# Rebalancing the early trips: ScalarE's share of the scaling, context load and quantisation order, and the order of VectorE's work in the main group loop

A Trainium2 kernel in raw Bass, reviewed for correctness before it was run.

## The reference

~~~python
import numpy as np
import jax
import jax.numpy as jnp
def _softmax(x, axis=-1):
    return jax.nn.softmax(x, axis=axis)
def _gelu(x):
    return jax.nn.gelu(x, approximate=True)
def _silu(x):
    return jax.nn.silu(x)
def _sigmoid(x):
    return jax.nn.sigmoid(x)
def _layernorm(x, axis=-1, eps=1e-05):
    m = jnp.mean(x, axis=axis, keepdims=True)
    v = jnp.var(x, axis=axis, keepdims=True)
    return (x - m) / jnp.sqrt(v + eps)
def _scatter_add(tgt, idx, src, axis=0):
    return tgt.at[idx].add(src)
def _segment_sum(src, seg, n):
    return jax.ops.segment_sum(src, seg, n)
kernel_name = 'mk_flamingo_gated_d1_seqx_r8_660eb1'
def setup_inputs(seed: int=0):
    np.random.seed(seed)
    _w = jnp.asarray
    def _rec_inputs():
        import jax
        import jax.numpy as jnp
        _rk = jax.random.key(seed)
        x = -0.000125 + 0.9999 * jax.random.normal(jax.random.fold_in(_rk, 1), (2, 256, 512), jnp.float32)
        _lenS = 256 - jax.random.randint(jax.random.fold_in(_rk, 7), (2,), 0, max(1, 256 // 4) + 1, jnp.int32)
        _lenS2 = 512 - jax.random.randint(jax.random.fold_in(_rk, 8), (2,), 0, max(1, 512 // 4) + 1, jnp.int32)
        _ctx_4096P = jax.random.normal(jax.random.fold_in(_rk, 11), (2, 16, 512), jnp.float32)
        _ctx_4096c = jax.random.dirichlet(jax.random.fold_in(_rk, 511), 0.3 * jnp.ones((16,), jnp.float32), (2, 512))
        _ctx_4096t = jnp.einsum('bsk,bkd->bsd', _ctx_4096c, _ctx_4096P)
        _ctx_4096t = _ctx_4096t * jax.lax.rsqrt(jnp.mean(jnp.square(_ctx_4096t)) + 1e-12) * 0.953939
        ctx_4096 = -5.72187e-05 + 0.999849 * (_ctx_4096t + 0.3 * jax.random.normal(jax.random.fold_in(_rk, 611), (2, 512, 512), jnp.float32))
        _g = jax.random.normal(jax.random.fold_in(_rk, 9001), (2, 1), jnp.float32)
        _g = jnp.sign(_g) * jnp.maximum(jnp.abs(_g), 1.0) + (_g == 0) * 1.0
        g_xattn = _g[0]
        g_ffn = _g[1]
        return (x, ctx_4096, g_xattn, g_ffn)
    x, ctx_4096, g_xattn, g_ffn = _rec_inputs()
    def _L0_xattn_setup():
        import jax, jax.numpy as jnp
        import numpy as np
        QMIN = 0.0
        QMAX = 255.0
        def fake_quant(x, scale, zp):
            s = scale.reshape(())
            z = zp.reshape(())
            q = jnp.clip(jnp.round(x / s + z), QMIN, QMAX)
            return (q - z) * s
        key = jax.random.key(seed)
        k1, k2 = jax.random.split(key)
        B, M, K, N = (4, 256, 512, 512)
        x1 = jax.random.normal(k1, (B, M, K), dtype=jnp.float32)
        x2 = jax.random.normal(k2, (B, K, N), dtype=jnp.float32)
        x1_scale = jnp.full((1,), 8.0 / 255.0, dtype=jnp.float32)
        x1_zp = jnp.full((1,), 128.0, dtype=jnp.float32)
        x2_scale = jnp.full((1,), 8.0 / 255.0, dtype=jnp.float32)
        x2_zp = jnp.full((1,), 128.0, dtype=jnp.float32)
        return {'x1': x1, 'x2': x2, 'x1_scale': x1_scale, 'x1_zp': x1_zp, 'x2_scale': x2_scale, 'x2_zp': x2_zp}
    _L0_xattn_all = _L0_xattn_setup()
    _L0_xattn_in = {k: v for k, v in _L0_xattn_all.items() if k in ('x1_scale', 'x1_zp', 'x2_scale', 'x2_zp')}
    del _L0_xattn_all
    def _L0_ffn_setup():
        import jax, jax.numpy as jnp
        import numpy as np
        FP8_MAX = 448.0
        CHUNK = 128
        def _quant_dequant_fp8(x):
            M, K = x.shape
            C = K // CHUNK
            xr = x.reshape(M, C, CHUNK)
            amax = jnp.max(jnp.abs(xr), axis=-1, keepdims=True)
            scale = jnp.maximum(amax, 0.0001) / FP8_MAX
            q = (xr / scale).astype(jnp.float8_e4m3fn)
            deq = q.astype(jnp.float32) * scale
            return deq.reshape(M, K)
        key = jax.random.key(seed)
        k0, k1, k2, k3, k4 = jax.random.split(key, 5)
        B, L, H, I = (2, 512, 512, 1792)
        X0 = jax.random.normal(k0, (B, L, H), dtype=jnp.float32)
        W0 = (jax.random.normal(k1, (I, H), dtype=jnp.float32) * 0.02).astype(jnp.bfloat16)
        bias0 = (jax.random.normal(k2, (I,), dtype=jnp.float32) * 0.02).astype(jnp.bfloat16)
        W1 = (jax.random.normal(k3, (H, I), dtype=jnp.float32) * 0.02).astype(jnp.bfloat16)
        bias1 = (jax.random.normal(k4, (H,), dtype=jnp.float32) * 0.02).astype(jnp.bfloat16)
        return {'X0': X0, 'W0': W0, 'bias0': bias0, 'W1': W1, 'bias1': bias1}
    _L0_ffn_all = _L0_ffn_setup()
    _L0_ffn_in = {k: v for k, v in _L0_ffn_all.items() if k in ('W0', 'bias0', 'W1', 'bias1')}
    del _L0_ffn_all
    return {'x': x, 'ctx_4096': ctx_4096, 'g_xattn': g_xattn, 'g_ffn': g_ffn, 'L0_xattn_x1_scale': _L0_xattn_in['x1_scale'], 'L0_xattn_x1_zp': _L0_xattn_in['x1_zp'], 'L0_xattn_x2_scale': _L0_xattn_in['x2_scale'], 'L0_xattn_x2_zp': _L0_xattn_in['x2_zp'], 'L0_ffn_W0': _L0_ffn_in['W0'], 'L0_ffn_bias0': _L0_ffn_in['bias0'], 'L0_ffn_W1': _L0_ffn_in['W1'], 'L0_ffn_bias1': _L0_ffn_in['bias1']}
def reference(x, ctx_4096, g_xattn, g_ffn, L0_xattn_x1_scale, L0_xattn_x1_zp, L0_xattn_x2_scale, L0_xattn_x2_zp, L0_ffn_W0, L0_ffn_bias0, L0_ffn_W1, L0_ffn_bias1):
    import jax
    import jax.numpy as jnp
    def _L0_xattn_ref(x1, x2, x1_scale, x1_zp, x2_scale, x2_zp):
        import jax, jax.numpy as jnp
        import numpy as np
        QMIN = 0.0
        QMAX = 255.0
        def fake_quant(x, scale, zp):
            s = scale.reshape(())
            z = zp.reshape(())
            q = jnp.clip(jnp.round(x / s + z), QMIN, QMAX)
            return (q - z) * s
        q1 = fake_quant(x1, x1_scale, x1_zp)
        q2 = fake_quant(x2, x2_scale, x2_zp)
        return jnp.matmul(q1, q2)
    def _L0_ffn_ref(X0, W0, bias0, W1, bias1):
        import jax, jax.numpy as jnp
        import numpy as np
        FP8_MAX = 448.0
        CHUNK = 128
        def _quant_dequant_fp8(x):
            M, K = x.shape
            C = K // CHUNK
            xr = x.reshape(M, C, CHUNK)
            amax = jnp.max(jnp.abs(xr), axis=-1, keepdims=True)
            scale = jnp.maximum(amax, 0.0001) / FP8_MAX
            q = (xr / scale).astype(jnp.float8_e4m3fn)
            deq = q.astype(jnp.float32) * scale
            return deq.reshape(M, K)
        B, L, H = X0.shape
        compute_dtype = W0.dtype
        X = X0.astype(compute_dtype).astype(jnp.float32).reshape(-1, H)
        W0d = _quant_dequant_fp8(W0.astype(jnp.float32))
        W1d = _quant_dequant_fp8(W1.astype(jnp.float32))
        Xd = _quant_dequant_fp8(X)
        D = Xd @ W0d.T + bias0.astype(jnp.float32)
        D = jax.nn.gelu(D, approximate=False)
        D = D.astype(compute_dtype).astype(jnp.float32)
        Dd = _quant_dequant_fp8(D)
        E = Dd @ W1d.T + bias1.astype(jnp.float32)
        return E.astype(compute_dtype).reshape(B, L, H)
    x = x + jnp.tanh(g_xattn[0]) * _L0_xattn_ref(_layernorm(x, axis=-1), ctx_4096, L0_xattn_x1_scale, L0_xattn_x1_zp, L0_xattn_x2_scale, L0_xattn_x2_zp)
    x = x + jnp.tanh(g_ffn[0]) * _L0_ffn_ref(_layernorm(x, axis=-1), L0_ffn_W0, L0_ffn_bias0, L0_ffn_W1, L0_ffn_bias1)
    return x
_drawn_inputs = setup_inputs
def setup_inputs(seed=0):
    import zlib
    import numpy as np
    out = dict(_drawn_inputs(seed))
    spreads = {}
    factors = {'L0_ffn_W0': 4.362, 'L0_ffn_bias0': 8.0, 'L0_ffn_W1': 4.159, 'L0_ffn_bias1': 48.32}
    for name, (base, spread) in spreads.items():
        noise = np.random.default_rng([zlib.crc32(name.encode()), seed]).standard_normal(out[name].shape)
        drawn = base * np.exp(spread * noise) if base else spread * noise
        out[name] = jnp.asarray(drawn.astype(out[name].dtype))
    for name, factor in factors.items():
        out[name] = (out[name] * factor).astype(out[name].dtype)
    return out
~~~

## The kernel before

This version passed the check below.

~~~python
from contextlib import ExitStack
import concourse.bass as bass
from concourse import mybir
ALU = mybir.AluOpType
ACT = mybir.ActivationFunctionType
AX = mybir.AxisListType
F32 = mybir.dt.float32
F32R = mybir.dt.float32r
BF16 = mybir.dt.bfloat16
U16 = mybir.dt.uint16
U8 = mybir.dt.uint8
I32 = mybir.dt.int32
P = 128
FP8_MAX = 448.0
AMAX_FLOOR = 1e-4
LN_EPS = 1e-5
ROOT_MAGIC = 0x5F3759DF
ROOT_STEPS = 12
UNIT = 4
BUFS = 4
YBUFS = 3
DIAGS = 6
W1_BEFORE_X = 3
SHARES = [0, 0, 0, 0, 0, 3, 3, 3, 3, 3, 3, 3, 3, 3, 3, 3, 3, 3, 3, 3, 3, 3, 3, 3, 3]
def plan(HC, IC, TT):
    half = (IC + 1) // 2 // UNIT * UNIT + (UNIT if (IC + 1) // 2 % UNIT else 0)
    parts = [(0, half), (half, IC - half)]
    w0 = [("w0", k, 0, 2 * HC) for k in range(IC // 2)]
    xg = [("x", k, 0, 2 * HC) for k in range(TT // 2)]
    w1 = [("w1", h, c, n) for h in range(HC) for c, n in parts]
    dg = [("d", i, c, n) for i in range(TT) for c, n in parts]
    groups = w0 + w1[:W1_BEFORE_X] + xg + w1[W1_BEFORE_X:] + dg
    units = []
    for kind, k, c0, n in groups:
        if kind in ("w0", "x"):
            units.append([(kind, 2 * k + r, 0, HC) for r in range(2)])
        else:
            units.append([(kind, k, c, min(UNIT, c0 + n - c)) for c in range(c0, c0 + n, UNIT)])
    return groups, units
def gated_ffn(nc, x, ctx_in, g_xattn, g_ffn, s1, z1, s2, z2, W0, bias0, W1, bias1, out):
    B, S, H = x.shape
    K = ctx_in.shape[1]
    I = W0.shape[0]
    TOK = B * S
    TT = TOK // P
    TB = S // P
    HC = H // P
    IC = I // P
    KC = K // P
    assert K == H and KC == UNIT and HC == UNIT and IC % 2 == 0 and TT % 2 == 0
    groups, units = plan(HC, IC, TT)
    G = len(groups)
    first_unit = [sum(len(u) for u in units[:g]) for g in range(G + 1)]
    X0 = next(g for g in range(G) if groups[g][0] == "x")
    D0 = next(g for g in range(G) if groups[g][0] == "d")
    XEND = X0 + TT // 2
    QW = 2 * UNIT
    INV = 1.0 / (FP8_MAX * FP8_MAX)
    COLS = [(c, min(UNIT, IC - c)) for c in range(0, IC, UNIT)]
    JOBS = [(i, c, w) for i in range(TT) for c, w in COLS]
    slots = list(range(XEND, D0))
    jobs_at = {g: [n for n in range(len(JOBS)) if n * len(slots) // len(JOBS) == g - XEND] for g in slots}
    ATT_AT = {2 + i: i for i in range(TT)}
    X1_AT = {4 + i: i for i in range(TT)}
    ROOT_AT = {4 + 1: (0, 0), 4 + 2: (0, 8), 4 + 3: (2, 0), 4 + 4: (2, 8)}
    NORM_AT = {6 + i: i for i in range(TT)}
    MOVE_AT = {n: n for n in range(TT)}
    CTX_AT = {0 + n: n for n in range(2 * B)}
    assert 4 + TT - 2 <= X0 + TT // 2 - 3
    ACT_CHUNKS = [SHARES[g] for g in range(G)]
    with ExitStack() as ctx:
        def sb(name, shape, dt):
            return ctx.enter_context(nc.sbuf_tensor(name, shape, dt))
        def sem(name):
            return ctx.enter_context(nc.semaphore(name))
        xs = sb("xs", [P, TT, H], F32)
        cs = sb("cs", [P, B, KC, H], F32)
        w0s = sb("w0s", [P, IC, H], BF16)
        w1s = sb("w1s", [P, HC, I], BF16)
        b0s = sb("b0s", [1, I], BF16)
        b1s = sb("b1s", [1, H], BF16)
        prow = sb("prow", [1, 6], F32)
        ones = sb("ones", [1, P], F32)
        ident = sb("ident", [P, P], F32)
        scale_row = sb("scale_row", [1, P], BF16)
        pc = sb("pc", [P, 6], F32)
        S1, Z1, S2, Z2, GX, GF = [pc[:, n:n + 1] for n in range(6)]
        rs = sb("rs", [P, 2], F32)
        nz = sb("nz", [P, 2], F32)
        th = sb("th", [P, 2], F32)
        ss12 = sb("ss12", [P, 1], F32)
        att_gain = sb("att_gain", [P, 1], F32)
        stats = sb("stats", [P, TT, nc.vector.BN_STATS_DIM], F32)
        mv = sb("mv", [P, TT, nc.vector.BN_AGGR_DIM], F32)
        ve = sb("ve", [P, TT], F32)
        vh = sb("vh", [P, TT], F32)
        rr = sb("rr", [P, TT], F32)
        rstd = sb("rstd", [P, TT], F32)
        nmr = sb("nmr", [P, TT], F32)
        qx_scale = sb("qx_scale", [P, TT], F32)
        qx_mean = sb("qx_mean", [P, TT], F32)
        qx_bias = sb("qx_bias", [P, TT], F32)
        ln = sb("ln", [P, TT, H], F32)
        lq = sb("lq", [P, TT, H], U8)
        cq = sb("cq", [P, B, KC, H], U8)
        q1t = sb("q1t", [P, KC, TOK], F32)
        xb = sb("xb", [P, TT, H], BF16)
        am = sb("am", [P, BUFS, QW], F32)
        amf = sb("amf", [P, BUFS, QW], F32)
        qr = sb("qr", [P, BUFS, QW], F32)
        yy = sb("yy", [P, YBUFS, QW * P], F32)
        mag = sb("mag", [P, BUFS, QW * P], BF16)
        tt = sb("tt", [P, BUFS, QW * P], BF16)
        diag = sb("diag", [P, DIAGS, UNIT, P], BF16)
        w0t = sb("w0t", [P, HC, I], F32R)
        xt = sb("xt", [P, HC, TOK], F32R)
        w1t = sb("w1t", [P, IC, H], F32R)
        dt_ = sb("dt_", [P, 2, IC, P], F32R)
        dact = w0s[:, :, :].rearrange("p t h -> p (t h)")[:, 0:TT * I].rearrange("p (i n) -> p i n", i=TT)
        assert TT * I <= IC * H
        eb = sb("eb", [P, 2, H], BF16)
        tbank = ctx.enter_context(nc.psum_tensor("tbank", [P, 2, 512], F32))
        abank = ctx.enter_context(nc.psum_tensor("abank", [P, 2, 512], F32))
        fbank = ctx.enter_context(nc.psum_tensor("fbank", [P, 2, 512], F32))
        ebank = ctx.enter_context(nc.psum_tensor("ebank", [P, 2, 512], F32))
        FBANKS = [fbank[:, 0, :], fbank[:, 1, :], abank[:, 0, :], abank[:, 1, :]]
        x_in = [sem(f"x_in{b}") for b in range(B)]
        ctx_sem = [sem(f"ctx_sem{b}") for b in range(B)]
        w0_in = [sem(f"w0_in{n}") for n in range(IC // 2)]
        w1_in = [sem(f"w1_in{h}") for h in range(HC)]
        bias_in = sem("bias_in")
        par_in = sem("par_in")
        const_ready = sem("const_ready")
        ident_step = sem("ident_step")
        par_bc = sem("par_bc")
        par_ready = sem("par_ready")
        tanh_ready = sem("tanh_ready")
        dve_step = sem("dve_step")
        qx_ready = sem("qx_ready")
        norm_ready = sem("norm_ready")
        lq_step = sem("lq_step")
        fq_ready = sem("fq_ready")
        cq_step = sem("cq_step")
        cq_ready = sem("cq_ready")
        q1_tr = sem("q1_tr")
        q1_ready = sem("q1_ready")
        att_done = sem("att_done")
        x1_ready = sem("x1_ready")
        xb_ready = sem("xb_ready")
        amax_ready = sem("amax_ready")
        scale_ready = sem("scale_ready")
        y_dve = sem("y_dve")
        y_act = sem("y_act")
        exp_ready = sem("exp_ready")
        t_ready = sem("t_ready")
        diag_ready = sem("diag_ready")
        tr_done = sem("tr_done")
        op_ready = sem("op_ready")
        f1_done = sem("f1_done")
        d_ready = sem("d_ready")
        f2_done = sem("f2_done")
        e_ready = sem("e_ready")
        res_ready = sem("res_ready")
        out_sem = sem("out_sem")
        x_d = x.rearrange("b (t p) h -> p (b t) h", p=P)
        ctx_d = ctx_in.rearrange("b (c p) n -> p b c n", p=P)
        w0_d = W0.rearrange("(t p) h -> p t h", p=P)
        w1_d = W1.rearrange("(t p) i -> p t i", p=P)
        out_d = out.rearrange("b (t p) h -> p (b t) h", p=P)
        def source(g):
            kind, k, c0, n = groups[g]
            if kind == "w0":
                return w0s[:, 2 * k:2 * k + 2, :].rearrange("p t h -> p (t h)")
            if kind == "x":
                return xb[:, 2 * k:2 * k + 2, :].rearrange("p t h -> p (t h)")
            return (w1s if kind == "w1" else dact)[:, k, c0 * P:(c0 + n) * P]
        def acts(g):
            return sum(n > 0 for n in ACT_CHUNKS[:g + 1])
        def wait_y_free(eng, g):
            if g >= YBUFS:
                eng.wait_ge(t_ready, first_unit[g - YBUFS + 1])
        def wait_mag_free(eng, g):
            if g >= BUFS:
                eng.wait_ge(tr_done, first_unit[g - BUFS + 1])
        block = ctx.enter_context(nc.Block())
        @block.sync
        def _(sp):
            sp.dma_start(w0s[:, 0:2, :], w0_d[:, 0:2, :]).then_inc(w0_in[0], 16)
            for b in range(B):
                sp.dma_start(xs[:, b * TB:(b + 1) * TB, :], x_d[:, b * TB:(b + 1) * TB, :]).then_inc(x_in[b], 16)
            for n, v in enumerate((s1, z1, s2, z2, g_xattn, g_ffn)):
                sp.dma_start(prow[:, n:n + 1], v.rearrange("(a n) -> a n", a=1)).then_inc(par_in, 16)
            for n in range(1, IC // 2):
                sp.dma_start(w0s[:, 2 * n:2 * n + 2, :], w0_d[:, 2 * n:2 * n + 2, :]).then_inc(w0_in[n], 16)
                if n <= B:
                    sp.dma_start(cs[:, n - 1], ctx_d[:, n - 1]).then_inc(ctx_sem[n - 1], 16)
            for h in range(HC):
                sp.dma_start(w1s[:, h, :], w1_d[:, h, :]).then_inc(w1_in[h], 16)
            sp.dma_start(b0s[:, :], bias0.rearrange("(a n) -> a n", a=1)).then_inc(bias_in, 16)
            sp.dma_start(b1s[:, :], bias1.rearrange("(a n) -> a n", a=1)).then_inc(bias_in, 16)
            for i in range(TT):
                sp.wait_ge(res_ready, i + 1)
                sp.dma_start(out_d[:, i, :], xs[:, i, :]).then_inc(out_sem, 16)
            sp.wait_ge(out_sem, 16 * TT)
        @block.gpsimd
        def _(pool):
            pool.memset(ones[:, :], 1.0).then_inc(const_ready, 1)
            pool.memset(scale_row[:, :], FP8_MAX * FP8_MAX).then_inc(const_ready, 1)
            pool.memset(ident[:, :], 0.0).then_inc(ident_step, 1)
            pool.wait_ge(ident_step, 1)
            pool.affine_select(out=ident[:, :], in_=ident[:, :], compare_op=ALU.not_equal, fill=1.0, base=0,
                               pattern=[[-1, P]], channel_multiplier=1).then_inc(const_ready, 1)
            def diagonals(g):
                pool.wait_ge(amax_ready, g + 1)
                c = 0
                for j, (_, _, _, w) in enumerate(units[g]):
                    u = first_unit[g] + j
                    if u >= DIAGS:
                        pool.wait_ge(tr_done, u - DIAGS + 1)
                    src = amf[:, g % BUFS, c:c + w].unsqueeze(2).broadcast_to((P, w, P))
                    pool.affine_select(out=diag[:, u % DIAGS, 0:w, :], in_=src, compare_op=ALU.is_equal, fill=0.0,
                                       base=0, pattern=[[0, w], [-1, P]], channel_multiplier=1).then_inc(diag_ready, 1)
                    c += w
            for g in range(G):
                diagonals(g)
        @block.vector
        def _(dve):
            steps = [0]
            def mark(ins):
                steps[0] += 1
                ins.then_inc(dve_step, 1)
                return steps[0]
            def chain(ins):
                dve.wait_ge(dve_step, mark(ins))
            def moments(i):
                chain(dve.bn_stats(stats[:, i, :], xs[:, i, :]))
                return mark(dve.bn_aggr(mv[:, i, :], stats[:, i, :]))
            root_at = [0]
            def root_step(tiles, n):
                a, h, r, y = ve[:, tiles], vh[:, tiles], rstd[:, tiles], rr[:, tiles]
                dve.wait_ge(dve_step, root_at[0])
                if n == 0:
                    ins = dve.tensor_scalar(a, mv[:, tiles, 1], LN_EPS, None, ALU.add)
                elif n == 1:
                    ins = dve.tensor_scalar(r.bitcast(I32), a.bitcast(I32), -0.5, float(ROOT_MAGIC), ALU.mult, ALU.add)
                elif n == 2:
                    ins = dve.tensor_scalar(h, a, -0.5, None, ALU.mult)
                elif n % 3 == 0:
                    ins = dve.tensor_tensor(y, r, r, ALU.mult)
                elif n % 3 == 1:
                    ins = dve.tensor_tensor(y, y, h, ALU.mult)
                else:
                    ins = dve.scalar_tensor_tensor(out=r, in0=y, scalar=1.5, in1=r, op0=ALU.add, op1=ALU.mult)
                root_at[0] = mark(ins)
            def minus_mean(tiles):
                dve.wait_ge(dve_step, root_at[0])
                dve.scalar_tensor_tensor(out=nmr[:, tiles], in0=mv[:, tiles, 0], scalar=-1.0, in1=rstd[:, tiles],
                                         op0=ALU.mult, op1=ALU.mult).then_inc(norm_ready, 1)
            def between(g, n):
                if g in ROOT_AT:
                    first_tile, n0 = ROOT_AT[g]
                    tiles = slice(first_tile, first_tile + 2)
                    if n0 + n < ROOT_STEPS:
                        root_step(tiles, n0 + n)
                    elif n0 + n == ROOT_STEPS:
                        minus_mean(tiles)
            at_amax = {}
            def amax(g):
                kind, k, c0, n = groups[g]
                if kind == "w0":
                    dve.wait_ge(w0_in[k], 16)
                elif kind == "x":
                    dve.wait_ge(xb_ready, 2 * k + 2)
                elif kind == "w1":
                    dve.wait_ge(w1_in[k], 16)
                else:
                    done = [m for m, (i, c, w) in enumerate(JOBS) if i == k and c < c0 + n][-1] + 1
                    dve.wait_ge(d_ready, done)
                at_amax[g] = mark(dve.tensor_reduce(am[:, g % BUFS, 0:n], source(g).rearrange("p (c e) -> p c e", e=P),
                                                    AX.X, ALU.max, apply_absolute_value=True))
            def floor_amax(g):
                n = groups[g][3]
                if g >= BUFS:
                    dve.wait_ge(diag_ready, first_unit[g - BUFS + 1])
                dve.wait_ge(dve_step, at_amax[g])
                dve.tensor_scalar(amf[:, g % BUFS, 0:n], am[:, g % BUFS, 0:n], AMAX_FLOOR, None,
                                  ALU.max).then_inc(amax_ready, 1)
            def invert(g):
                n = groups[g][3]
                dve.wait_ge(amax_ready, g + 1)
                dve.reciprocal(qr[:, g % BUFS, 0:n], amf[:, g % BUFS, 0:n]).then_inc(scale_ready, 1)
            def divide(g):
                n = groups[g][3] - ACT_CHUNKS[g]
                wait_y_free(dve, g)
                dve.wait_ge(scale_ready, g + 1)
                r = qr[:, g % BUFS, 0:n].unsqueeze(2).broadcast_to((P, n, P))
                dve.tensor_tensor(yy[:, g % YBUFS, 0:n * P].rearrange("p (c e) -> p c e", e=P),
                                  source(g)[:, 0:n * P].rearrange("p (c e) -> p c e", e=P), r,
                                  ALU.mult).then_inc(y_dve, 1)
            def mask(g):
                bits = mag[:, g % BUFS, 0:groups[g][3] * P].bitcast(U16)
                dve.wait_ge(exp_ready, g + 1)
                return mark(dve.tensor_scalar(bits, bits, 0x7F80, 0x8040, ALU.bitwise_and, ALU.bitwise_or))
            def floor(g, at):
                m = mag[:, g % BUFS, 0:groups[g][3] * P]
                dve.wait_ge(dve_step, at)
                return mark(dve.tensor_scalar(m, m, -24.0 * 2.0 ** -6, None, ALU.min))
            def add_up(g, at):
                if ACT_CHUNKS[g]:
                    dve.wait_ge(y_act, acts(g))
                wait_mag_free(dve, g)
                dve.wait_ge(dve_step, at)
                c = 0
                for j, (_, _, _, w) in enumerate(units[g]):
                    cols = slice(c * P, (c + w) * P)
                    dve.scalar_tensor_tensor(out=tt[:, g % BUFS, cols], in0=yy[:, g % YBUFS, cols], scalar=FP8_MAX,
                                             in1=mag[:, g % BUFS, cols], op0=ALU.mult,
                                             op1=ALU.subtract).then_inc(t_ready, 1)
                    c += w
                    between(g, 6 + j)
            def finish(i):
                dve.wait_ge(e_ready, i + 1)
                dve.scalar_tensor_tensor(out=xs[:, i, :], in0=eb[:, i % 2, :], scalar=th[:, 1:2], in1=xs[:, i, :],
                                         op0=ALU.mult, op1=ALU.add).then_inc(res_ready, 1)
            amax(0)
            floor_amax(0)
            invert(0)
            divide(0)
            for i in range(TT):
                dve.wait_ge(x_in[i // TB], 16)
                at = moments(i)
            dve.wait_ge(par_bc, 1)
            chain(dve.tensor_copy(pc[:, :], ebank[:, 0, 0:6]))
            dve.tensor_scalar(nz[:, 0:1], Z1, -1.0, None, ALU.mult)
            dve.tensor_scalar(nz[:, 1:2], Z2, -1.0, None, ALU.mult)
            at_rs = mark(dve.reciprocal(rs[:, 0:1], S1))
            dve.reciprocal(rs[:, 1:2], S2)
            dve.tensor_tensor(ss12[:, :], S1, S2, ALU.mult).then_inc(par_ready, 1)
            root_at[0] = at
            for n in range(ROOT_STEPS):
                root_step(slice(0, TT), n)
            dve.wait_ge(dve_step, root_at[0])
            dve.wait_ge(dve_step, at_rs)
            chain(dve.tensor_scalar(qx_scale[:, :], rstd[:, :], rs[:, 0:1], None, ALU.mult))
            chain(dve.tensor_tensor(qx_mean[:, :], mv[:, :, 0], qx_scale[:, :], ALU.mult))
            dve.tensor_scalar(qx_bias[:, :], qx_mean[:, :], -1.0, Z1, ALU.mult, ALU.add).then_inc(qx_ready, 1)
            amax(1)
            floor_amax(1)
            invert(1)
            for g in range(G):
                if g == 4:
                    dve.wait_ge(tanh_ready, 1)
                    dve.wait_ge(par_ready, 1)
                    chain(dve.tensor_tensor(att_gain[:, :], th[:, 0:1], ss12[:, :], ALU.mult))
                if g in X1_AT:
                    i = X1_AT[g]
                    dve.wait_ge(att_done, i + 1)
                    dve.scalar_tensor_tensor(out=xs[:, i, :], in0=FBANKS[i], scalar=att_gain[:, 0:1], in1=xs[:, i, :],
                                             op0=ALU.mult, op1=ALU.add).then_inc(x1_ready, 1)
                    dve.wait_ge(x1_ready, i + 1)
                    root_at[0] = moments(i)
                if g + 1 < G:
                    divide(g + 1)
                between(g, 0)
                if g + 2 < G:
                    amax(g + 2)
                between(g, 1)
                at = mask(g)
                between(g, 2)
                if g + 2 < G:
                    floor_amax(g + 2)
                between(g, 3)
                at = floor(g, at)
                between(g, 4)
                if g + 2 < G:
                    invert(g + 2)
                between(g, 5)
                add_up(g, at)
                if g >= D0 + 4 and (g - D0) % 2 == 0:
                    finish((g - D0) // 2 - 2)
            for i in range((G - 1 - D0) // 2 - 1, TT):
                finish(i)
        @block.scalar
        def _(act):
            def quant_x(i):
                act.wait_ge(qx_ready, 1)
                act.activation(lq[:, i, :], xs[:, i, :], ACT.Identity, scale=qx_scale[:, i:i + 1],
                               bias=qx_bias[:, i:i + 1]).then_inc(lq_step, 1)
            def lift_x(i):
                act.wait_ge(lq_step, i + 1)
                act.activation(ln[:, i, :], lq[:, i, :], ACT.Identity, bias=nz[:, 0:1]).then_inc(fq_ready, 1)
            def quant_ctx(n):
                b, c = n // 2, n % 2 * (KC // 2)
                part = slice(c, c + KC // 2)
                act.wait_ge(ctx_sem[b], 16)
                act.activation(cq[:, b, part], cs[:, b, part], ACT.Identity, scale=rs[:, 1:2], bias=Z2).then_inc(cq_step, 1)
                act.wait_ge(cq_step, n + 1)
                act.activation(cs[:, b, part], cq[:, b, part], ACT.Identity, bias=nz[:, 1:2]).then_inc(cq_ready, 1)
            def move_q1(i):
                act.wait_ge(q1_tr, i + 1)
                act.activation(q1t[:, :, i * P:(i + 1) * P], FBANKS[i].rearrange("p (c t) -> p c t", c=KC),
                               ACT.Copy).then_inc(q1_ready, 1)
            def normalise(i):
                act.wait_ge(norm_ready, i // 2 + 1)
                act.activation(xb[:, i, :], xs[:, i, :], ACT.Identity, scale=rstd[:, i:i + 1],
                               bias=nmr[:, i:i + 1]).then_inc(xb_ready, 1)
            def divide(g):
                n = groups[g][3]
                act.wait_ge(scale_ready, g + 1)
                wait_y_free(act, g)
                src = source(g)
                for c in range(n - ACT_CHUNKS[g], n):
                    ins = act.activation(yy[:, g % YBUFS, c * P:(c + 1) * P], src[:, c * P:(c + 1) * P], ACT.Copy,
                                         scale=qr[:, g % BUFS, c:c + 1])
                ins.then_inc(y_act, 1)
            def exponent(g):
                n = groups[g][3] * P
                if ACT_CHUNKS[g]:
                    act.wait_ge(y_act, acts(g))
                act.wait_ge(y_dve, g + 1)
                wait_mag_free(act, g)
                act.activation(mag[:, g % BUFS, 0:n], yy[:, g % YBUFS, 0:n], ACT.Copy,
                               scale=16.0 * FP8_MAX).then_inc(exp_ready, 1)
            def move(g):
                for j, (kind, k, c, w) in enumerate(units[g]):
                    u = first_unit[g] + j
                    act.wait_ge(tr_done, u + 1)
                    src = tbank[:, u % 2, 0:w * P].rearrange("p (c t) -> p c t", c=w)
                    if kind == "w0":
                        dst = w0t[:, :, k * P:(k + 1) * P]
                    elif kind == "x":
                        dst = xt[:, :, k * P:(k + 1) * P]
                    elif kind == "w1":
                        dst = w1t[:, c:c + w, k * P:(k + 1) * P]
                    else:
                        if k >= 2:
                            act.wait_ge(f2_done, k - 1)
                        dst = dt_[:, k % 2, c:c + w, :]
                    act.activation(dst, src, ACT.Copy).then_inc(op_ready, 1)
            def gelu(n):
                i, c, w = JOBS[n]
                act.wait_ge(f1_done, n + 1)
                act.activation(dact[:, i, c * P:(c + w) * P], FBANKS[n % 4][:, 0:w * P], ACT.Gelu,
                               scale=INV).then_inc(d_ready, 1)
            def second(i):
                act.wait_ge(f2_done, i + 1)
                if i >= 2:
                    act.wait_ge(res_ready, i - 1)
                act.activation(eb[:, i % 2, :], ebank[:, i % 2, :], ACT.Copy, scale=INV).then_inc(e_ready, 1)
            if ACT_CHUNKS[0]:
                divide(0)
            exponent(0)
            act.wait_ge(par_ready, 1)
            act.activation(th[:, :], pc[:, 4:6], ACT.Tanh).then_inc(tanh_ready, 1)
            for i in range(TT):
                quant_x(i)
                if i:
                    lift_x(i - 1)
            lift_x(TT - 1)
            for g in range(G + 1):
                if g + 1 < G:
                    if ACT_CHUNKS[g + 1]:
                        divide(g + 1)
                    exponent(g + 1)
                if g >= 1:
                    move(g - 1)
                    for n in jobs_at.get(g - 1, ()):
                        gelu(n)
                if g in MOVE_AT:
                    move_q1(MOVE_AT[g])
                if g in CTX_AT:
                    quant_ctx(CTX_AT[g])
                if g in NORM_AT:
                    normalise(NORM_AT[g])
                if g >= D0 + 3 and (g - D0) % 2 == 1:
                    second((g - D0) // 2 - 1)
            for i in range((G - D0 - 1) // 2, TT):
                second(i)
        @block.tensor
        def _(pe):
            pe.wait_ge(par_in, 6 * 16)
            pe.wait_ge(const_ready, 3)
            pe.matmul(ebank[:, 0, 0:6], ones[:, :], prow[:, :], start=True, stop=True).then_inc(par_bc, 1)
            def turn_q1(i):
                pe.wait_ge(fq_ready, i + 1)
                for c in range(KC):
                    last = pe.transpose(FBANKS[i][:, c * P:(c + 1) * P], ln[:, i, c * P:(c + 1) * P], ident[:, :])
                last.then_inc(q1_tr, 1)
            def attend(i):
                pe.wait_ge(q1_ready, i + 1)
                pe.wait_ge(cq_ready, 2 * (i // TB) + 2)
                for c in range(KC):
                    last = pe.matmul(FBANKS[i], q1t[:, c, i * P:(i + 1) * P], cs[:, i // TB, c, :],
                                     start=(c == 0), stop=(c == KC - 1))
                last.then_inc(att_done, 1)
            def turn(g):
                q = g % BUFS
                c0 = 0
                for j, (_, _, _, w) in enumerate(units[g]):
                    u = first_unit[g] + j
                    pe.wait_ge(t_ready, u + 1)
                    pe.wait_ge(diag_ready, u + 1)
                    if u >= 2:
                        pe.wait_ge(op_ready, u - 1)
                    for c in range(w):
                        dst = tbank[:, u % 2, c * P:(c + 1) * P]
                        cols = slice((c0 + c) * P, (c0 + c + 1) * P)
                        pe.matmul(dst, tt[:, q, cols], diag[:, u % DIAGS, c, :], start=True, stop=False)
                        last = pe.matmul(dst, mag[:, q, cols], diag[:, u % DIAGS, c, :], start=False, stop=True)
                    last.then_inc(tr_done, 1)
                    c0 += w
            def first(n):
                i, c0, w = JOBS[n]
                if n < 4:
                    pe.wait_ge(x1_ready, n + 1)
                else:
                    pe.wait_ge(d_ready, n - 3)
                bank = FBANKS[n % 4][:, 0:w * P]
                pe.matmul(bank, scale_row[:, :], b0s[:, c0 * P:(c0 + w) * P], start=True, stop=False)
                for c in range(HC):
                    last = pe.matmul(bank, xt[:, c, i * P:(i + 1) * P], w0t[:, c, c0 * P:(c0 + w) * P],
                                     start=False, stop=(c == HC - 1))
                last.then_inc(f1_done, 1)
            def second(g):
                _, i, c0, n = groups[g]
                bank = ebank[:, i % 2, :]
                if c0 == 0:
                    if i >= 2:
                        pe.wait_ge(e_ready, i - 1)
                    pe.matmul(bank, scale_row[:, :], b1s[:, :], start=True, stop=False)
                for j, (_, _, c1, w) in enumerate(units[g]):
                    pe.wait_ge(op_ready, first_unit[g] + j + 1)
                    for c in range(c1, c1 + w):
                        last = pe.matmul(bank, dt_[:, i % 2, c, :], w1t[:, c, :], start=False, stop=(c == IC - 1))
                if c0 + n == IC:
                    last.then_inc(f2_done, 1)
            for i in range(TT):
                turn_q1(i)
            for g in range(G):
                turn(g)
                if g in ATT_AT:
                    attend(ATT_AT[g])
                if g == XEND:
                    pe.wait_ge(bias_in, 2 * 16)
                    pe.wait_ge(op_ready, first_unit[XEND])
                for n in jobs_at.get(g, ()):
                    first(n)
                if g > D0:
                    second(g - 1)
            second(G - 1)
_INS = ['x', 'ctx_4096', 'g_xattn', 'g_ffn', 'L0_xattn_x1_scale', 'L0_xattn_x1_zp', 'L0_xattn_x2_scale',
        'L0_xattn_x2_zp', 'L0_ffn_W0', 'L0_ffn_bias0', 'L0_ffn_W1', 'L0_ffn_bias1']
def kernel(**inputs):
    import numpy as _np
    import concourse.bacc as _bacc
    from concourse import mybir as _mybir
    from concourse.bass_utils import run_bass_kernel_spmd as _run
    nc = _bacc.Bacc("TRN2", target_bir_lowering=False, num_devices=1)
    arrays, args = {}, []
    for name in _INS:
        a = _np.ascontiguousarray(inputs[name])
        arrays[f"in_{name}"] = a
        args.append(nc.dram_tensor(f"in_{name}", a.shape, _mybir.dt.from_np(a.dtype), kind="ExternalInput").ap())
    o = nc.dram_tensor("out_0", inputs["x"].shape, _mybir.dt.float32, kind="ExternalOutput").ap()
    gated_ffn(nc, *args, o)
    r = _run(nc, [arrays], core_ids=[0])
    return r.results[0]["out_0"]
~~~

## The change

The change shortens the attention phase at the head of the pipeline. The first half of the context is loaded before the bulk of W0, and its first quantisation step runs on ScalarE ahead of the quantisation of x, so that the context operand is ready when the first attention matmuls want it. In the VectorE loop, each trip first issues the next group's divide, the amax after it and the mask, and only then waits for the attention result and forms the residual, so the quantisation pipeline does not stall behind `att_done`. ScalarE also takes four chunks instead of three of each later group.

~~~diff
--- before.py
+++ after.py
@@ -20,9 +20,9 @@
 BUFS = 4
 YBUFS = 3
 DIAGS = 6
 W1_BEFORE_X = 3
-SHARES = [0, 0, 0, 0, 0, 3, 3, 3, 3, 3, 3, 3, 3, 3, 3, 3, 3, 3, 3, 3, 3, 3, 3, 3, 3]
+SHARES = [0, 0, 0, 0, 0, 4, 4, 4, 4, 4, 4, 4, 4, 4, 4, 4, 4, 4, 4, 4, 4, 4, 4, 4, 4]
 def plan(HC, IC, TT):
     half = (IC + 1) // 2 // UNIT * UNIT + (UNIT if (IC + 1) // 2 % UNIT else 0)
     parts = [(0, half), (half, IC - half)]
     w0 = [("w0", k, 0, 2 * HC) for k in range(IC // 2)]
@@ -64,9 +64,9 @@
     X1_AT = {4 + i: i for i in range(TT)}
     ROOT_AT = {4 + 1: (0, 0), 4 + 2: (0, 8), 4 + 3: (2, 0), 4 + 4: (2, 8)}
     NORM_AT = {6 + i: i for i in range(TT)}
     MOVE_AT = {n: n for n in range(TT)}
-    CTX_AT = {0 + n: n for n in range(2 * B)}
+    CTX_AT = {0 + n - 1: n for n in range(1, 2 * B)}
     assert 4 + TT - 2 <= X0 + TT // 2 - 3
     ACT_CHUNKS = [SHARES[g] for g in range(G)]
     with ExitStack() as ctx:
         def sb(name, shape, dt):
@@ -189,12 +189,14 @@
             for b in range(B):
                 sp.dma_start(xs[:, b * TB:(b + 1) * TB, :], x_d[:, b * TB:(b + 1) * TB, :]).then_inc(x_in[b], 16)
             for n, v in enumerate((s1, z1, s2, z2, g_xattn, g_ffn)):
                 sp.dma_start(prow[:, n:n + 1], v.rearrange("(a n) -> a n", a=1)).then_inc(par_in, 16)
+            sp.dma_start(cs[:, 0], ctx_d[:, 0]).then_inc(ctx_sem[0], 16)
             for n in range(1, IC // 2):
                 sp.dma_start(w0s[:, 2 * n:2 * n + 2, :], w0_d[:, 2 * n:2 * n + 2, :]).then_inc(w0_in[n], 16)
-                if n <= B:
-                    sp.dma_start(cs[:, n - 1], ctx_d[:, n - 1]).then_inc(ctx_sem[n - 1], 16)
+                if n == 2:
+                    for b in range(1, B):
+                        sp.dma_start(cs[:, b], ctx_d[:, b]).then_inc(ctx_sem[b], 16)
             for h in range(HC):
                 sp.dma_start(w1s[:, h, :], w1_d[:, h, :]).then_inc(w1_in[h], 16)
             sp.dma_start(b0s[:, :], bias0.rearrange("(a n) -> a n", a=1)).then_inc(bias_in, 16)
             sp.dma_start(b1s[:, :], bias1.rearrange("(a n) -> a n", a=1)).then_inc(bias_in, 16)
@@ -347,8 +349,16 @@
             amax(1)
             floor_amax(1)
             invert(1)
             for g in range(G):
+                if g + 1 < G:
+                    divide(g + 1)
+                between(g, 0)
+                if g + 2 < G:
+                    amax(g + 2)
+                between(g, 1)
+                at = mask(g)
+                between(g, 2)
                 if g == 4:
                     dve.wait_ge(tanh_ready, 1)
                     dve.wait_ge(par_ready, 1)
                     chain(dve.tensor_tensor(att_gain[:, :], th[:, 0:1], ss12[:, :], ALU.mult))
@@ -358,16 +368,8 @@
                     dve.scalar_tensor_tensor(out=xs[:, i, :], in0=FBANKS[i], scalar=att_gain[:, 0:1], in1=xs[:, i, :],
                                              op0=ALU.mult, op1=ALU.add).then_inc(x1_ready, 1)
                     dve.wait_ge(x1_ready, i + 1)
                     root_at[0] = moments(i)
-                if g + 1 < G:
-                    divide(g + 1)
-                between(g, 0)
-                if g + 2 < G:
-                    amax(g + 2)
-                between(g, 1)
-                at = mask(g)
-                between(g, 2)
                 if g + 2 < G:
                     floor_amax(g + 2)
                 between(g, 3)
                 at = floor(g, at)
@@ -451,8 +453,9 @@
                 divide(0)
             exponent(0)
             act.wait_ge(par_ready, 1)
             act.activation(th[:, :], pc[:, 4:6], ACT.Tanh).then_inc(tanh_ready, 1)
+            quant_ctx(0)
             for i in range(TT):
                 quant_x(i)
                 if i:
                     lift_x(i - 1)
~~~

## The check

The check is the build for the chip, then a run in the instruction-level simulator with its race detector on. The run must end, and the outputs must be finite and agree with the reference within bounds. The ways it can end:

A. it passes
B. a data race: two accesses to the same memory (SBUF, PSUM or DRAM) that nothing orders, a PSUM bank conflict among them
C. a semaphore race: a wait that different increments can meet, or an increment or clear that is not ordered with a wait and can change what the wait sees
D. deadlock or hang: instructions wait on each other for ever, whether the build finds the cycle, the simulator stops, or the run times out
E. NaN or inf turns up in an output or on the way
F. wrong values: finite, but they differ from the reference by more than the check allows
G. a read of memory that was never written or still holds another tile's data, or an access out of bounds
H. the build refuses the kernel: no space, an operand or instruction that the hardware rules do not allow, or a check of the builder such as low-precision accumulation
I. the chip stops the program with an error

## The review, before the run

Sizes: TT=4, HC=4, KC=4, IC=14, G=25. Groups 0–6 are w0, 7–9 w1, 10–11 x, 12–16 w1 and 17–24 d.

**SHARES 4.** The affected groups hold 8 or 6 chunks, so VectorE keeps 4 or 2 and `y_dve` still rises once per group. ScalarE fills the disjoint upper columns of `yy` and increments `y_act` on its last chunk. `acts(g)` counts groups, not chunks, so the waits still match. Safe.

**Context loads.** `cs[:, 0]` is loaded once before the W0 loop and `cs[:, 1]` once at `n == 2`. Each increments its own `ctx_sem` by 16, and SP waits on nothing before them. Safe.

**quant_ctx order.** The calls run n=0, then 1, 2, 3 at trips 0, 1, 2, so `cq_step >= n + 1` matches call order and `cq_ready` ends at 4. `attend` needs 2 or 4. `quant_ctx(0)` reads `rs[:, 1:2]`, `nz[:, 1:2]` and Z2 after `act.wait_ge(par_ready, 1)`. That increment sits on the `ss12` instruction, issued after all of those writes on the same engine. Safe.

**Deadlock.** At trip 4+i, VectorE waits for `att_done >= i + 1`. `attend(i)` follows `turn(2 + i)`, whose `t_ready` came from `add_up` two trips earlier. The moves that `turn` needs come from ScalarE trip i+2, which needs `divide(i + 3)`, already issued. `mask(g)` needs `exponent(g)`, from ScalarE trip g-1. `normalise(0)` at ScalarE trip 6 needs `minus_mean` in VectorE trip 6, which needs `exponent(6)` and `attend(2)`. No cycle.

**PSUM and xs.** X1 still waits on `att_done`. `first` still waits on `x1_ready`. Each FBANKS entry is its own bank. Safe.

**Moments against the square-root steps.** This place deserves the least trust. `X1_AT` is {4:0, 5:1, 6:2, 7:3}. `ROOT_AT` starts tiles 0–1 at trip 5 and tiles 2–3 at trip 7, both with step 0.

The old order ran X1 and `root_at[0] = moments(i)` at the top of the trip, so `between(5, 0)` saw both tiles' new moments. Now `between(g, 0)`, `between(g, 1)` and `between(g, 2)` come first.

At trip 5, `between(5, 0)` runs `tensor_scalar(a, mv[:, tiles, 1], LN_EPS, ...)` over tiles 0 and 1. Only tile 0 has been refreshed, at trip 4. Tile 1 still holds the variance of the original x from the first layer norm. `between(5, 1)` forms the seed from that `a`, and `between(5, 2)` forms `h = -0.5 * a`.

Only after that does X1(1) run and `moments(1)` overwrite `mv`. Steps 3–11 use `r`, `y` and `h` and never read `mv` or `a` again. The iteration therefore converges cleanly to the reciprocal root of the old variance. Trip 7 does the same to tile 3.

The wait does not help. At trip 5 `root_at[0]` is still the mark from `moments(0)`, so the stale read is satisfied at once. The read is ordered after the initial `moments(1)` and before the new one by `dve_step` on one engine, so it is not a race. The memory was written, so it is not an uninitialised read.

**Size of the error.** The variance of x is about 1. The attention term sums 512 products of unit-size values, which gives a standard deviation near 15–20, scaled by |tanh(g)| ≥ 0.76. The variance of x1 is therefore in the hundreds, and `rstd` for tiles 1 and 3 is more than ten times too large.

`minus_mean` uses the fresh mean with the wrong `rstd`, so the row is centred but over-scaled. The per-chunk fp8 scale carries that factor through. The GELU input grows from about 2 to tens, and so does the FFN output. Half of the tokens are grossly wrong, yet finite. No step divides by zero or overflows.

Chances: A 3%, B 2%, C 1%, D 2%, E 1%, F 90%, G 0.5%, H 0.5%, I 0%.

Forecast: F

## The result

The version gave wrong values.

~~~text
output 0 (2, 256, 512): relative error 2.983e+00 (under 2e-2 is asked for); farthest at (1, 153, 237): -385.8606872558594 for -35.01325988769531
~~~

## The repair

A later version passed the same check. Against the failing version:

~~~diff
--- before.py
+++ after.py
@@ -20,8 +20,8 @@
 BUFS = 4
 YBUFS = 3
 DIAGS = 6
-W1_BEFORE_X = 3
-SHARES = [0, 0, 0, 0, 0, 4, 4, 4, 4, 4, 4, 4, 4, 4, 4, 4, 4, 4, 4, 4, 4, 4, 4, 4, 4]
+W1_BEFORE_X = 4
+SHARES = [0, 0, 0, 0, 0, 4, 4, 4, 3, 3, 5, 5, 3, 3, 3, 3, 3, 3, 3, 3, 3, 3, 3, 3, 3, 3, 3, 3, 3, 3, 3, 3, 3, 3, 3, 3, 3, 3, 3, 3, 3, 3]
 def plan(HC, IC, TT):
     half = (IC + 1) // 2 // UNIT * UNIT + (UNIT if (IC + 1) // 2 % UNIT else 0)
     parts = [(0, half), (half, IC - half)]
@@ -60,13 +60,13 @@
     JOBS = [(i, c, w) for i in range(TT) for c, w in COLS]
     slots = list(range(XEND, D0))
     jobs_at = {g: [n for n in range(len(JOBS)) if n * len(slots) // len(JOBS) == g - XEND] for g in slots}
-    ATT_AT = {2 + i: i for i in range(TT)}
-    X1_AT = {4 + i: i for i in range(TT)}
-    ROOT_AT = {4 + 1: (0, 0), 4 + 2: (0, 8), 4 + 3: (2, 0), 4 + 4: (2, 8)}
-    NORM_AT = {6 + i: i for i in range(TT)}
+    ATT_AT = {1 + i: i for i in range(TT)}
+    X1_AT = {5 + i: i for i in range(TT)}
+    ROOT_AT = {5 + 1: (0, -3), 5 + 2: (0, 5), 5 + 3: (2, -3), 5 + 4: (2, 5)}
+    NORM_AT = {7 + i: i for i in range(TT)}
     MOVE_AT = {n: n for n in range(TT)}
     CTX_AT = {0 + n - 1: n for n in range(1, 2 * B)}
-    assert 4 + TT - 2 <= X0 + TT // 2 - 3
+    assert 5 + TT - 2 <= X0 + TT // 2 - 3
     ACT_CHUNKS = [SHARES[g] for g in range(G)]
     with ExitStack() as ctx:
         def sb(name, shape, dt):
@@ -262,7 +262,7 @@
                 if g in ROOT_AT:
                     first_tile, n0 = ROOT_AT[g]
                     tiles = slice(first_tile, first_tile + 2)
-                    if n0 + n < ROOT_STEPS:
+                    if 0 <= n0 + n < ROOT_STEPS:
                         root_step(tiles, n0 + n)
                     elif n0 + n == ROOT_STEPS:
                         minus_mean(tiles)
@@ -358,7 +358,7 @@
                 between(g, 1)
                 at = mask(g)
                 between(g, 2)
-                if g == 4:
+                if g == 5:
                     dve.wait_ge(tanh_ready, 1)
                     dve.wait_ge(par_ready, 1)
                     chain(dve.tensor_tensor(att_gain[:, :], th[:, 0:1], ss12[:, :], ALU.mult))
~~~

## Which parts matter

Each of these was run through the same check:

- the repair without its part at lines 265 to 265 (from `if n0 + n < ROOT_STEPS:`) of the failing version: passed the check
- the repair without its part at lines 361 to 361 (from `if g == 4:`) of the failing version: passed the check
- only the part of the repair at lines 63 to 69 (from `ATT_AT = {2 + i: i for i in range(TT)}`) of the failing version: deadlocked ("DeadlockException: Deadlock detected! / simulate(): machine quiescent with 10 timeline(s) still parked — deadlock: /   core 0 I-143: parked on SemWait { wait: SyncWait { sync_type: semaphore, id: 134, ant_name: Some("amax_ready"), wait_mode: sem_ge_imm, wait_value: Some(12), wait_reg: None }, receive_overhead_ns: 8 }")
- only the part of the repair at lines 361 to 361 (from `if g == 4:`) of the failing version: read memory that it had not written, or went out of bounds ("RuntimeError: Attempt to read data for sbuf tensor att_gain (id: 21) accessed memory that's uninitialized")
- the repair without its part at lines 23 to 24 (from `W1_BEFORE_X = 3`) of the failing version: deadlocked ("DeadlockException: Deadlock detected! / simulate(): machine quiescent with 10 timeline(s) still parked — deadlock: /   core 0 I-143: parked on SemWait { wait: SyncWait { sync_type: semaphore, id: 134, ant_name: Some("amax_ready"), wait_mode: sem_ge_imm, wait_value: Some(12), wait_reg: None }, receive_overhead_ns: 8 }")
- the repair without its part at lines 63 to 69 (from `ATT_AT = {2 + i: i for i in range(TT)}`) of the failing version: read memory that it had not written, or went out of bounds ("RuntimeError: Attempt to read data for sbuf tensor att_gain (id: 21) accessed memory that's uninitialized")

## Why

**The fault.** The change moved the block under `if g in X1_AT:` from the top of the VectorE trip to a place after `between(g, 2)`. `ROOT_AT` kept its old entries. Square-root step 0 for a pair of tiles still ran in `between(g, 0)`, in the same trip in which the second tile of the pair gets its new moments.

`X1_AT` is {4:0, 5:1, 6:2, 7:3}, and `ROOT_AT` starts tiles 0–1 at trip 5 and tiles 2–3 at trip 7. At trip 5 the order is as follows:

1. `between(5, 0)` reads `mv[:, tiles, 1]` for tiles 0 and 1.
2. `between(5, 1)` forms the seed and `between(5, 2)` forms `h`.
3. Only then do X1 for tile 1 and `root_at[0] = moments(i)` run.

Tile 0 was refreshed at trip 4. Tile 1 still holds the variance of the original x. Steps 3 to 11 use only `r`, `y` and `h`, so they converge to the reciprocal root of the old variance. Trip 7 does the same to tile 3. `minus_mean` comes later and pairs the new mean with the wrong `rstd`.

The x normalised for the FFN is therefore over-scaled in tiles 1 and 3, and stays finite. The farthest element, (1, 153, 237), is token 256 + 153 = 409, which lies in tile 3.

**The repair.** The cure is in lines 63–69. X1 moves to trips 5–8, and the root work starts at trips 6 and 8 with offset -3. Step 0 then falls on `between(g, 3)`, after the moved block and `floor_amax(g + 2)`, when both tiles of the pair are fresh. This restores the order rather than silencing the check.

Alone, lines 63–69 deadlock. With `W1_BEFORE_X = 3` the x groups are 10 and 11. In VectorE trip 9, `amax(11)` waits for `xb_ready` 4. Later in the same trip, in `add_up`, comes the `minus_mean` of tiles 2–3. The wait needs `normalise(2)` on ScalarE, which waits for `norm_ready` 2 from that later `minus_mean`. `floor_amax(11)` never runs, which fits the parked wait for `amax_ready` 12. `W1_BEFORE_X = 4` delays the x groups by one trip, so `amax(12)` comes at trip 10, after that `minus_mean`. The assert, 7 <= 9 with the old value, does not catch this.

**Not needed.** The repair passes without the guard `0 <= n0 + n`. Steps -3, -2 and -1 fall into the branches 0, 1 and 2 of `n % 3` and do one more Newton step on the old `r`, which step 1 overwrites before anyone reads it. It also passes without `g == 5`, because `att_gain` is then only computed one trip early. With `g == 5` but X1 still at trip 4, `att_gain` is read before it is written, as two runs show.

**Not settled.** `W1_BEFORE_X` and `SHARES` were only run together, so the part played by the new shares is open; the deadlock argument does not involve them. The entries within lines 63–69 were not separated either. A smaller repair seems to follow: keep the failing version and set only `ROOT_AT` to `{5: (0, -3), 6: (0, 5), 7: (2, -3), 8: (2, 5)}` (not run). The size of the error was not traced to printed variances.

## On a chip

It would do the same harm on a chip: VectorE itself issues the stale read before the instructions that write the new moments, so tiles 1 and 3 get the wrong `rstd` whatever the timing. This rests on the order of the code; nothing was run on a chip.

## The review in hindsight

The review was right in both letter and cause. The deciding step was to lay `X1_AT` and `ROOT_AT` side by side and place each `between` call against the moved block: "Now `between(g, 0)`, `between(g, 1)` and `between(g, 2)` come first." It then saw that the wait on `root_at[0]` was still the mark of `moments(0)`, so nothing held the read back, and that steps 3–11 never return to `mv`.

It also ruled out a race and an uninitialised read for the right reasons: `dve_step` orders the read, and the first layer norm had written the memory.

The figures for the error, a variance "in the hundreds" and an `rstd` "more than ten times too large", are estimates that no run prints. The printed element, -385.9 for -35.0, is compatible with them but does not measure them.

## What to carry to other kernels

When a block moves within a loop trip, list every table keyed by the trip number, and check for each pair of producer and consumer in the same trip which one now comes first. A wait on a running mark such as `root_at[0]` does not cover a producer that is issued after that mark; if the producer has moved below, the wait is met by an older mark. Here the read was then stale but ordered, so it showed as wrong values. When the schedule is then shifted to repair this, check the later consumers too: here a shift by one trip without `W1_BEFORE_X = 4` turned the wrong values into a deadlock.
